# A change to a kernel

A Trainium2 kernel in Tile for eight cores. Each change is traced through the code before it is run; then its result is given, and at the end why.

## The inputs

From the reference program:

~~~python
kernel_name = 'mk_xattn_ffn_d2_seqx_r8_1b7051'
~~~

The reference program's inputs, by name, type and shape, before any split over the cores:

~~~text
x: bfloat16 [4, 512, 128]
ctx_1024: bfloat16 [4, 32, 128]
L0_xattn_Wq: bfloat16 [128, 128]
L0_xattn_bq: bfloat16 [128]
L0_xattn_Wk: bfloat16 [128, 128]
L0_xattn_bk: bfloat16 [128]
L0_xattn_Wv: bfloat16 [128, 128]
L0_xattn_bv: bfloat16 [128]
L0_xattn_Wo: bfloat16 [128, 128]
L0_xattn_bo: bfloat16 [128]
L0_ffn_We: bfloat16 [8, 128, 128]
L0_ffn_be: bfloat16 [8, 128]
L0_ffn_Wg: bfloat16 [128, 8]
L0_ffn_bg: bfloat16 [8]
L1_xattn_conv_w: bfloat16 [4, 128, 128]
L1_xattn_conv_b: bfloat16 [128]
L1_ffn_w_router: bfloat16 [8, 128]
L1_ffn_w1: bfloat16 [8, 128, 176]
L1_ffn_w2: bfloat16 [8, 176, 128]
L1_ffn_w3: bfloat16 [8, 128, 176]
~~~

## The kernel

This version passes the check below.

~~~python
import numpy as np
import concourse.bass as bass
from concourse import mybir
from concourse.libnrt import PhysicalAddress, get_dma_mask_from_physical, logical_to_physical_core_id
BF = mybir.dt.bfloat16
F32 = mybir.dt.float32
HF = mybir.dt.float16
ALU = mybir.AluOpType
ACTF = mybir.ActivationFunctionType
AX = mybir.AxisListType
EPS = 1e-5
STR = [1, 2, 4, 5, 6, 8, 9]
def input_shard_spec():
    return {
        "x": (("core_a", "core_b"), "hbm", None),
        "ctx_1024": (("core_a", "core_b"), None, None),
    }
def _tables():
    p = np.arange(128)
    eye = np.eye(128, dtype=np.float32)
    h = np.arange(16)
    mk = ((p[:, None] // 8) == h[None, :]).astype(np.float32)
    mv = (h[None, None, :] == 4 * np.arange(4)[None, :, None] + (p[:, None, None] // 32)).astype(np.float32)
    ob = np.repeat(mv, 8, axis=2).reshape(128, 512)
    base = np.concatenate([eye, mk, ob], axis=1)
    ns = -((np.arange(512)[None, :] // 32) == h[:, None]).astype(np.float32)
    lo = np.zeros((128, 14), np.float32)
    for i, c in enumerate(STR):
        e = (128 * c) // 176
        lo[:, i] = (128 * c + p) < 176 * (e + 1)
        lo[:, 7 + i] = 1 - lo[:, i]
    tau = 4 * (p % 32) + p // 32
    par = []
    for pid in range(8):
        hh = pid % 2
        s = 8 if hh == 0 else 32
        sa = (p[:, None] == p[None, :] + s).astype(np.float32)
        sb = (p[:, None] == p[None, :] + s - 128).astype(np.float32)
        e2 = np.zeros((128, 128), np.float32)
        e1 = np.zeros((128, 128), np.float32)
        if hh == 1:
            e2[np.arange(32), 96 + np.arange(32)] = 1.0
        else:
            e1[np.arange(8), 120 + np.arange(8)] = 1.0
        par.append(np.concatenate([sa, sb, e2, e1, lo, eye[:, tau]], axis=1))
    return base.astype(np.float16), ns.astype(np.float16), np.stack(par).astype(np.float16)
def kernel(tc, ins, outs):
    nc = tc.nc
    out = outs[0]
    base_np, ns_np, par_np = _tables()
    base_d = nc.inline_tensor(base_np, name="cbase")
    ns_d = nc.inline_tensor(ns_np, name="cnsel")
    par_d = nc.inline_tensor(par_np, name="cpar")
    V, S, T, G = nc.vector, nc.scalar, nc.tensor, nc.gpsimd
    with (
        tc.sbuf_pool(name="cst", bufs=1) as cp,
        tc.psum_pool(name="psa", bufs=4) as psa,
        tc.psum_pool(name="psb", bufs=3) as psb,
        tc.psum_pool(name="psf", bufs=1) as psf,
        tc.manual_schedule(engines={mybir.EngineType.Activation, mybir.EngineType.DVE, mybir.EngineType.PE}),
    ):
        def bankA(j, name, shape, dt=F32):
            return psa.tile(shape, dt, name=f"{name}{j}", tag="A")
        def bankB(j, name, shape, dt=F32):
            return psb.tile(shape, dt, name=f"{name}{j}", tag="B")
        warm = psf.tile([128, 512], F32, name="warm")
        def fill(cols):
            while cols > 0:
                n = min(cols, 512)
                T.matmul(warm[:, 0:n], lhsT=zt[:, 0:128], rhs=zt[:, 0:n], start=True, stop=True)
                cols -= n
        def sb(name, shape, dt=HF):
            return cp.tile(shape, dt, name=name)
        S.preload_act_table_set("natural_log_exp_and_others")
        def ld(name, shape, src, dt=BF, eng=nc.sync):
            t = cp.tile(shape, dt, name=name)
            eng.dma_start(out=t[:], in_=src)
            return t
        xin = ld("xin", [128, 2, 128], ins["x"].rearrange("b (j p) d -> p (b j) d", p=128))
        base = ld("base", [128, 656], base_d[:, :], HF)
        eye = base[:, 0:128]
        mk = base[:, 128:144]
        ob = base[:, 144:656].rearrange("p (g c) -> p g c", g=4)
        ctx = ld("ctx", [32, 128], ins["ctx_1024"].rearrange("b k d -> (b k) d"))
        wk_ = ld("Wk", [128, 128], ins["L0_xattn_Wk"][:, :])
        wq_ = ld("Wq", [128, 128], ins["L0_xattn_Wq"][:, :])
        nsel_t = ld("nsel", [16, 512], ns_d[:, :], HF)
        nsel = nsel_t[:].rearrange("p (g c) -> p g c", g=4)
        wv_ = ld("Wv", [128, 128], ins["L0_xattn_Wv"][:, :])
        wo_ = ld("Wo", [128, 128], ins["L0_xattn_Wo"][:, :])
        wg = ld("Wg", [128, 8], ins["L0_ffn_Wg"][:, :])
        we = ld("We", [128, 8, 128], ins["L0_ffn_We"].rearrange("e d o -> d e o"))
        cw = ld("cw", [128, 4, 128], ins["L1_xattn_conv_w"].rearrange("k d o -> d k o"))
        wr8 = ld("wr8", [8, 128], ins["L1_ffn_w_router"][:, :])
        w1 = ld("w1", [128, 8, 176], ins["L1_ffn_w1"].rearrange("e d h -> d e h"))
        w3 = ld("w3", [128, 8, 176], ins["L1_ffn_w3"].rearrange("e d h -> d e h"))
        w2 = ld("w2", [128, 11, 128], ins["L1_ffn_w2"].rearrange("e h d -> (e h) d").rearrange("(c p) d -> p c d", p=128))
        w1f = w1[:].rearrange("p e h -> p (e h)")
        w3f = w3[:].rearrange("p e h -> p (e h)")
        def ldrow(name, n, src):
            return ld(name, [1, n], src, eng=nc.gpsimd)
        bk = ldrow("bk", 128, ins["L0_xattn_bk"].rearrange("(o d) -> o d", o=1))
        bq = ldrow("bq", 128, ins["L0_xattn_bq"].rearrange("(o d) -> o d", o=1))
        bv = ldrow("bv", 128, ins["L0_xattn_bv"].rearrange("(o d) -> o d", o=1))
        bo = ldrow("bo", 128, ins["L0_xattn_bo"].rearrange("(o d) -> o d", o=1))
        be = ld("be", [8, 128], ins["L0_ffn_be"][:, :], eng=nc.gpsimd)
        bg = ldrow("bg", 8, ins["L0_ffn_bg"].rearrange("(o d) -> o d", o=1))
        cb = ldrow("cb", 128, ins["L1_xattn_conv_b"].rearrange("(o d) -> o d", o=1))
        pid = nc.gpsimd.partition_id()
        par = sb("par", [128, 654])
        nc.gpsimd.dma_start(out=par[:], in_=par_d[bass.ds(pid, 1), :, :].rearrange("a p c -> p (a c)"))
        sha = par[:, 0:128]
        shb = par[:, 128:256]
        e2 = par[0:32, 256:384]
        e1 = par[0:8, 384:512]
        eyeq = par[:, 526:654]
        ptid = nc.tensor.partition_id()
        zt = sb("zt", [128, 512], BF)
        V.memset(zt[:], 0.0)
        fill(1664)
        ones = sb("ones", [1, 128])
        V.memset(ones[:], 1.0)
        epst = sb("epst", [128, 1], F32)
        V.memset(epst[:], EPS)
        mhalf = sb("mhalf", [128, 1], F32)
        V.memset(mhalf[:], -0.5)
        recv = sb("recv", [8, 9, 128])
        V.memset(recv[:, 8, :], 0.0)
        def ln_stats(src, nm):
            st = sb(nm + "st", [128, 6], F32)
            V.bn_stats(out=st[:], in_=src)
            mvt = sb(nm + "mv", [128, 2], F32)
            V.bn_aggr(out=mvt[:], in_=st[:])
            return mvt
        def ln_rstd(mvt, nm, pool=False):
            rs = sb(nm + "rs", [128, 1], F32)
            if pool:
                G.tensor_tensor(out=rs[:], in0=mvt[:, 1:2], in1=epst[:], op=ALU.add)
                G.tensor_tensor(out=rs[:], in0=rs[:], in1=mhalf[:], op=ALU.pow)
                return rs
            lv = sb(nm + "lv", [128, 1], F32)
            S.activation(lv[:], mvt[:, 1:2], ACTF.Ln, bias=epst[:, 0:1])
            S.activation(rs[:], lv[:], ACTF.Exp, scale=-0.5)
            return rs
        def ln_apply(src, mvt, rs, nm, eng=V):
            xn = sb(nm + "xn", [128, 128])
            eng.tensor_scalar(out=xn[:], in0=src, scalar1=mvt[:, 0:1], scalar2=rs[:, 0:1], op0=ALU.subtract, op1=ALU.mult)
            return xn
        def transp(j, xn, nm, eng=V):
            pt = bankB(j, nm + "pt", [128, 128], HF)
            T.transpose(pt[:], xn[:], eye)
            t = sb(nm + "T", [128, 128])
            if eng is V:
                V.tensor_copy(t[:], pt[:])
            else:
                S.copy(t[:], pt[:])
            return t
        def kv_setup():
            ctp = bankB(0, "ctp", [128, 4, 32])
            T.matmul(ctp[:], lhsT=ctx[:], rhs=eye[0:32, 0:32].unsqueeze(1).to_broadcast([32, 4, 32]), start=True, stop=True)
            yield
            ctxT = sb("ctxT", [128, 128])
            V.tensor_copy(ctxT[:], ctp[:].rearrange("p a k -> p (a k)"))
            kp = bankB(1, "kp", [128, 32])
            T.matmul(kp[:], lhsT=wk_[:], rhs=ctxT[:, 0:32], start=True, stop=False)
            T.matmul(kp[:], lhsT=bk[:], rhs=ones[:, 0:32], start=False, stop=True)
            yield
            kf = sb("kf", [128, 16, 32])
            V.tensor_tensor(out=kf[:], in0=kp[:].unsqueeze(1).to_broadcast([128, 16, 32]),
                            in1=mk.unsqueeze(2).to_broadcast([128, 16, 32]), op=ALU.mult)
            W["kf"] = kf
            yield
            vp = bankB(1, "vp", [128, 128])
            T.matmul(vp[:], lhsT=ctxT[:], rhs=wv_[:], start=True, stop=False)
            T.matmul(vp[:], lhsT=ones[:], rhs=bv[:], start=False, stop=True)
            yield
            vb = sb("vb", [128, 4, 128])
            V.tensor_tensor(out=vb[:], in0=vp[:].unsqueeze(1).to_broadcast([128, 4, 128]), in1=ob, op=ALU.mult)
            W["vb"] = vb
            yield
        W = {}
        x2 = [None, None]
        ln3 = [None, None]
        def weighted(j, nm, yb, w):
            ya = sb(f"{nm}ya{j}", [128, 4, 128])
            yc = [sb(f"{nm}yc{j}{i}", [128, 2, 128]) for i in range(2)]
            for e in range(4):
                S.activation(ya[:, e, :], yb[0][:, e, :], ACTF.Copy, scale=w[:, e:e + 1])
            for i in range(2):
                V.tensor_tensor(out=yc[i][:], in0=yb[1][:, 2 * i:2 * i + 2, :], in1=w[:, 4 + 2 * i:6 + 2 * i].unsqueeze(2).to_broadcast([128, 2, 128]), op=ALU.mult)
            return [ya[:, 0, :], ya[:, 1, :], yc[0][:, 0, :], yc[0][:, 1, :], ya[:, 2, :], yc[1][:, 0, :], yc[1][:, 1, :], ya[:, 3, :]]
        def accum(acc, parts, last):
            for i, r in enumerate(parts):
                T.matmul(acc[:], lhsT=eye, rhs=r, start=(i == 0), stop=False)
            T.matmul(acc[:], lhsT=last[0][:], rhs=last[1][:], start=False, stop=True)
        def layer0(j):
            xj = xin[:, j, :]
            mvt = ln_stats(xj, f"a{j}")
            yield
            rs = ln_rstd(mvt, f"a{j}")
            xn = ln_apply(xj, mvt, rs, f"a{j}")
            yield
            xnT = transp(j, xn, f"a{j}", V if j == 0 else S)
            yield
            qp = bankB(j, "qp", [128, 128])
            T.matmul(qp[:], lhsT=bq[:], rhs=ones[:], start=True, stop=False)
            T.matmul(qp[:], lhsT=wq_[:], rhs=xnT[:], start=False, stop=True)
            qT = sb(f"qT{j}", [128, 128])
            S.copy(qT[:], qp[:])
            yield
            kf = W["kf"]
            sp = bankA(j, "sp", [128, 16, 32])
            T.matmul(sp[:].rearrange("p h k -> p (h k)"), lhsT=qT[:], rhs=kf[:].rearrange("p h k -> p (h k)"), start=True, stop=True)
            m = sb(f"m{j}", [128, 16])
            V.tensor_reduce(out=m[:], in_=sp[:], axis=AX.X, op=ALU.max)
            yield
            stp = bankA(j, "stp", [128, 4, 128])
            for g in range(4):
                T.matmul(stp[:, g, :], lhsT=kf[:, 4 * g:4 * g + 4, :].rearrange("p h k -> p (h k)"), rhs=qT[:], start=(g == 0), stop=False)
            yield
            mtp = bankB(j, "mtp", [16, 128], HF)
            T.transpose(mtp[:], m[:], eye)
            mT = sb(f"mT{j}", [16, 128])
            V.tensor_copy(mT[:], mtp[:])
            yield
            for g in range(4):
                T.matmul(stp[:, g, :], lhsT=nsel[:, g, :], rhs=mT[:], start=False, stop=(g == 3))
            pT = sb(f"pT{j}", [128, 4, 128])
            S.activation(pT[:], stp[:], ACTF.Exp, scale=float(1.0 / np.sqrt(8.0)))
            yield
            nd = bankA(j, "nd", [128, 128])
            for g in range(4):
                T.matmul(nd[:], lhsT=ob[:, g, :], rhs=pT[:, g, :], start=(g == 0), stop=(g == 3))
            rl = sb(f"rl{j}", [128, 128], F32)
            S.activation(rl[:], nd[:], ACTF.Ln)
            rd = sb(f"rd{j}", [128, 128], F32)
            S.activation(rd[:], rl[:], ACTF.Exp, scale=-1.0)
            yield
            num = bankB(j, "num", [128, 128])
            for g in range(4):
                T.matmul(num[:], lhsT=W["vb"][:, g, :], rhs=pT[:, g, :], start=(g == 0), stop=(g == 3))
            yield
            ap = bankB(j, "ap", [128, 128])
            T.matmul(ap[:], lhsT=ones[:], rhs=bo[:], start=True, stop=False)
            oT = sb(f"oT{j}", [128, 128])
            V.tensor_tensor(out=oT[:], in0=num[:], in1=rd[:], op=ALU.mult)
            T.matmul(ap[:], lhsT=oT[:], rhs=wo_[:], start=False, stop=True)
            yield
            x1 = sb(f"x1{j}", [128, 128], F32)
            V.tensor_tensor(out=x1[:], in0=ap[:], in1=xj, op=ALU.add)
            mvt = ln_stats(x1[:], f"b{j}")
            yield
            rs = ln_rstd(mvt, f"b{j}")
            xn2 = ln_apply(x1[:], mvt, rs, f"b{j}")
            yield
            lp = bankB(j, "lp", [128, 8])
            T.matmul(lp[:], lhsT=ones[:], rhs=bg[:], start=True, stop=False)
            xn2T = transp(j, xn2, f"b{j}", S if j == 0 else V)
            yield
            T.matmul(lp[:], lhsT=xn2T[:], rhs=wg[:], start=False, stop=True)
            mx = sb(f"mx{j}", [128, 8], F32)
            V.max(mx[:], lp[:])
            nl = sb(f"nl{j}", [128, 1], F32)
            V.tensor_scalar(out=nl[:], in0=mx[:, 0:1], scalar1=-1.0, scalar2=None, op0=ALU.mult)
            ex = sb(f"ex{j}", [128, 8], F32)
            S.activation(ex[:], lp[:], ACTF.Exp, bias=nl[:, 0:1])
            yield
            yb = [bankA(j, f"y{hb}", [128, 4, 128]) for hb in range(2)]
            for hb in range(2):
                T.matmul(yb[hb][:], lhsT=xn2T[:], rhs=we[:, 4 * hb:4 * hb + 4, :], start=True, stop=True)
            yield
            w = sb(f"gw{j}", [128, 8], F32)
            sm = sb(f"sm{j}", [128, 1], F32)
            V.scalar_tensor_tensor(out=w[:], in0=lp[:], scalar=mx[:, 1:2], in1=ex[:], op0=ALU.is_ge, op1=ALU.mult, accum_out=sm[:])
            w16 = sb(f"w16{j}", [128, 8])
            G.tensor_copy(w16[:], w[:])
            rsm = sb(f"rsm{j}", [128, 1], F32)
            V.reciprocal(rsm[:], sm[:])
            yield
            evac = weighted(j, "a", yb, w)
            yield
            wtp = bankB(j, "wtp", [8, 128])
            T.matmul(wtp[:], lhsT=w16[:], rhs=eye, start=True, stop=True)
            wT = sb(f"wT{j}", [8, 128])
            V.tensor_copy(wT[:], wtp[:])
            yield
            yp = bankB(j, "yp", [128, 128])
            accum(yp, evac, last=(wT, be))
            yield
            x2j = sb(f"x2{j}", [128, 128], F32)
            V.scalar_tensor_tensor(out=x2j[:], in0=yp[:], scalar=rsm[:, 0:1], in1=x1[:], op0=ALU.mult, op1=ALU.add)
            x2[j] = x2j
            mvt = ln_stats(x2j[:], f"c{j}")
            yield
            rs = ln_rstd(mvt, f"c{j}")
            ln3[j] = ln_apply(x2j[:], mvt, rs, f"c{j}")
            yield
        def interleave(*gens):
            gens = list(gens)
            while gens:
                for g in list(gens):
                    try:
                        next(g)
                        fill(FILL)
                    except StopIteration:
                        gens.remove(g)
        G0, G1, GK = layer0(0), layer0(1), kv_setup()
        wr = sb("wr", [128, 8])
        c3T = sb("c3T", [128, 8, 4])
        def router():
            wrp = bankB(1, "wrp", [128, 8])
            T.matmul(wrp[:], lhsT=wr8[:], rhs=eye[0:8, 0:8], start=True, stop=True)
            S.copy(wr[:], wrp[:])
        def conv1():
            c3p = bankB(0, "c3p", [128, 32], HF)
            T.transpose(c3p[:], ln3[0][0:32, :], eye[0:32, 0:32])
            S.copy(c3T[:].rearrange("p r k -> p (r k)"), c3p[:])
        def steps(seq):
            for t in seq.split():
                if t == "0":
                    next(G0)
                elif t == "1":
                    next(G1)
                elif t == "k":
                    next(GK)
                elif t == "r":
                    router()
                elif t == "c":
                    conv1()
                else:
                    fill(int(t))
        steps("0 1 k 800 k 0 1")
        steps("0 k 1 320 0 k 128")
        steps("0 1 256 0 0 k 128 1 0 1 384 r 1")
        steps("0 1 0 384 0 128 1 1 0 256 1")
        steps("0 640 0 512 1 384 0 0 256 1 0 1 256 1 0 1 1 0 0 1 384 0 1 1")
        steps("512 0 c 512 1 640 1")
        w2x = sb("w2x", [128, 14, 128], BF)
        mlo = sb("mlo", [128, 14], F32)
        G.tensor_copy(mlo[:], par[:, 512:526])
        for i, c in enumerate(STR):
            for k in (0, 7):
                G.tensor_scalar(out=w2x[:, i + k, :], in0=w2[:, c, :], scalar1=mlo[:, i + k:i + k + 1], scalar2=None, op0=ALU.mult)
        cvp = bankB(0, "cvp", [8, 128])
        T.matmul(cvp[:], lhsT=ones[:, 0:8], rhs=cb[:], start=True, stop=False)
        for k in range(4):
            T.matmul(cvp[:], lhsT=c3T[:, :, k], rhs=cw[:, k, :], start=False, stop=(k == 3))
        comp = sb("comp", [8, 128])
        S.copy(comp[:], cvp[:])
        rcv = recv[:, 0:8, :]
        with tc.collective(replica_groups=[list(range(8))], shared_outs=[rcv], sems=1) as cc:
            inc = cc.remote_dma_broadcast_einops(rcv, comp[:], remote_sem=cc.sems[0], repeat="R p f -> S p R f")
            cc.wait_inc(cc.sems[0], inc, acquire=[rcv])
        mine = [sb(f"mine{j}", [128, 128], BF) for j in (0, 1)]
        every = [sb(f"every{k}", [32, n, 512], BF) for k, n in enumerate((8, 4, 4))]
        for k in range(3):
            G.memset(every[k][:].rearrange("p r f -> p (r f)").bitcast(F32), 0.0)
        ces = [(c, e) for e in range(8) for c in range(11) if 176 * e < 128 * (c + 1) and 176 * (e + 1) > 128 * c]
        class L1:
            def __init__(t, j):
                t.j = j
            def x3_(t):
                j = t.j
                shp = bankB(j, "shp", [128, 128])
                T.matmul(shp[:], lhsT=sha, rhs=ln3[j][:], start=True, stop=False)
                if j == 0:
                    T.matmul(shp[:], lhsT=shb, rhs=ln3[1][:], start=False, stop=True)
                else:
                    T.matmul(shp[:], lhsT=e2, rhs=ctx[:], start=False, stop=False)
                    T.matmul(shp[:], lhsT=e1, rhs=recv[:, bass.ds(ptid + 1, 1), :].rearrange("p a d -> p (a d)"), start=False, stop=True)
                t.x3 = sb(f"x3{j}", [128, 128], F32)
                V.tensor_tensor(out=t.x3[:], in0=shp[:], in1=x2[j][:], op=ALU.add)
            def bn(t):
                t.stt = sb(f"d{t.j}st", [128, 6], F32)
                V.bn_stats(out=t.stt[:], in_=t.x3[:])
            def ag(t):
                j = t.j
                t.mv = sb(f"d{j}mv", [128, 2], F32)
                V.bn_aggr(out=t.mv[:], in_=t.stt[:])
                t.rs = ln_rstd(t.mv, f"d{j}", pool=(j == 1))
                if j == 0:
                    S.preload_act_table_set("silu_and_others")
            def xn(t):
                t.xn4 = ln_apply(t.x3[:], t.mv, t.rs, f"d{t.j}", V if t.j == 0 else G)
            def xt(t):
                t.xT = transp(t.j, t.xn4, f"d{t.j}", V if t.j == 0 else S)
            def lg(t):
                t.lp = bankB(t.j, "l4p", [128, 8])
                T.matmul(t.lp[:], lhsT=t.xT[:], rhs=wr[:], start=True, stop=True)
            def gate1(t):
                j = t.j
                t.mx = sb(f"mx4{j}", [128, 8], F32)
                V.max(t.mx[:], t.lp[:])
                t.df = sb(f"df4{j}", [128, 8], F32)
                V.tensor_scalar(out=t.df[:], in0=t.lp[:], scalar1=t.mx[:, 0:1], scalar2=None, op0=ALU.subtract)
                t.mk = sb(f"mk4{j}", [128, 8], F32)
                V.tensor_scalar(out=t.mk[:], in0=t.lp[:], scalar1=t.mx[:, 1:2], scalar2=None, op0=ALU.is_ge)
                t.th = sb(f"th4{j}", [128, 8], F32)
                S.activation(t.th[:], t.df[:], ACTF.Tanh, scale=0.5)
            def gate2(t):
                j = t.j
                t.dn = sb(f"dn4{j}", [128, 8], F32)
                G.tensor_scalar(out=t.dn[:], in0=t.th[:], scalar1=-1.0, scalar2=1.0, op0=ALU.mult, op1=ALU.add)
                t.up = sb(f"up4{j}", [128, 8], F32)
                G.tensor_scalar(out=t.up[:], in0=t.th[:], scalar1=1.0, scalar2=None, op0=ALU.add)
            def gate2r(t):
                V.reciprocal(t.dn[:], t.dn[:])
            def gate3(t):
                j = t.j
                t.ex = sb(f"ex4{j}", [128, 8], F32)
                t.sm = sb(f"sm4{j}", [128, 1], F32)
                V.scalar_tensor_tensor(out=t.ex[:], in0=t.up[:], scalar=1.0, in1=t.dn[:], op0=ALU.mult, op1=ALU.mult, accum_out=t.sm[:])
                t.wu = sb(f"gu4{j}", [128, 8], F32)
                G.tensor_tensor(out=t.wu[:], in0=t.mk[:], in1=t.ex[:], op=ALU.mult)
            def gate3r(t):
                t.rsm = sb(f"rsm4{t.j}", [128, 1], F32)
                V.reciprocal(t.rsm[:], t.sm[:])
                t.w = sb(f"gw4{t.j}", [128, 8], F32)
                G.tensor_scalar(out=t.w[:], in0=t.wu[:], scalar1=t.rsm[:, 0:1], scalar2=None, op0=ALU.mult)
            def x3c(t):
                t.x3h = sb(f"x3h{t.j}", [128, 128])
                (G if t.j == 0 else V).tensor_copy(t.x3h[:], t.x3[:])
            def h(t, gi):
                a, b = GR[gi]
                if gi == 0:
                    t.sl = [sb(f"sl{t.j}{g}", [128, 4, 128], BF) for g in range(3)]
                    t.vv = [sb(f"vv{t.j}{g}", [128, 4, 128], BF) for g in range(3)]
                    t.hb = {}
                h1 = bankA(t.j, f"h1_{a}_", [128, 4, 128])
                for c in range(a, b):
                    T.matmul(h1[:, c - a, :], lhsT=w1f[:, 128 * c:128 * c + 128], rhs=t.xT[:], start=True, stop=True)
                h3 = bankA(t.j, f"h3_{a}_", [128, 4, 128])
                for c in range(a, b):
                    T.matmul(h3[:, c - a, :], lhsT=w3f[:, 128 * c:128 * c + 128], rhs=t.xT[:], start=True, stop=True)
                t.hb[gi] = (h1, h3)
            def silu(t, gi):
                a, b = GR[gi]
                S.activation(t.sl[gi][:, 0:b - a, :], t.hb[gi][0][:, 0:b - a, :], ACTF.Silu)
            def mul(t, gi):
                a, b = GR[gi]
                V.tensor_tensor(out=t.vv[gi][:, 0:b - a, :], in0=t.hb[gi][1][:, 0:b - a, :], in1=t.sl[gi][:, 0:b - a, :], op=ALU.mult)
            def z(t, e0, e1_):
                if e0 == 0:
                    t.yb = [None, None]
                for e in range(e0, e1_):
                    if e % 4 == 0:
                        t.yb[e // 4] = bankB(t.j, f"z{e // 4}_", [128, 4, 128])
                    cs = [c for (c, ee) in ces if ee == e]
                    for i, c in enumerate(cs):
                        if c not in STR:
                            r = w2[:, c, :]
                        else:
                            lo = (128 * c) // 176 == e
                            r = w2x[:, STR.index(c) + (0 if lo else 7), :]
                        T.matmul(t.yb[e // 4][:, e % 4, :], lhsT=t.vv[c // 4][:, c % 4, :], rhs=r, start=(i == 0), stop=(i == len(cs) - 1))
            def evA(t, e0):
                if e0 == 0:
                    t.ya = [sb(f"bya{t.j}{i}", [128, 2, 128]) for i in range(2)]
                for e in (e0, e0 + 1):
                    S.activation(t.ya[e // 2][:, e % 2, :], t.yb[0][:, e, :], ACTF.Copy, scale=t.w[:, e:e + 1])
            def evD(t):
                t.yc = [sb(f"byc{t.j}{i}", [128, 2, 128]) for i in range(2)]
                for i in range(2):
                    V.tensor_tensor(out=t.yc[i][:], in0=t.yb[1][:, 2 * i:2 * i + 2, :], in1=t.w[:, 4 + 2 * i:6 + 2 * i].unsqueeze(2).to_broadcast([128, 2, 128]), op=ALU.mult)
            def acc(t):
                parts = [q[i][:, k, :] for i in range(2) for q in (t.ya, t.yc) for k in range(2)]
                parts = [t.x3h[:]] + parts
                t.op = bankA(t.j, "op", [128, 128])
                for n, r in enumerate(parts):
                    T.matmul(t.op[:], lhsT=eyeq, rhs=r, start=(n == 0), stop=(n == 8))
            def fin(t):
                V.tensor_copy(mine[t.j][:], t.op[:])
        GR = [(0, 4), (4, 8), (8, 11)]
        t0, t1 = L1(0), L1(1)
        t0.x3_()
        t0.x3c()
        t0.bn()
        t0.ag()
        fill(512)
        t1.x3_()
        t0.xn()
        fill(896)
        t1.bn()
        t0.xt()
        t1.ag()
        fill(256)
        t0.lg()
        t0.h(0)
        t0.silu(0)
        t0.h(1)
        t1.xn()
        t0.silu(1)
        t0.gate1()
        t1.x3c()
        t0.mul(0)
        t0.gate2()
        t1.xt()
        t0.h(2)
        t0.mul(1)
        t0.gate2r()
        t1.lg()
        t0.silu(2)
        t0.gate3()
        t1.h(0)
        t0.mul(2)
        t1.silu(0)
        t1.gate1()
        t1.gate2()
        t0.gate3r()
        t0.z(0, 4)
        t1.h(1)
        t1.mul(0)
        t1.gate2r()
        t1.silu(1)
        t0.z(4, 8)
        t0.evA(0)
        t1.h(2)
        t1.gate3()
        t1.mul(1)
        t1.silu(2)
        t0.evA(2)
        t1.gate3r()
        t0.evD()
        t1.mul(2)
        t1.z(0, 4)
        t0.acc()
        t1.evA(0)
        t0.fin()
        t1.z(4, 8)
        t1.evA(2)
        t1.evD()
        t1.acc()
        t1.fin()
        quads = out.rearrange("b (h j p i) d -> p (b h) j (i d)", h=2, j=2, i=4)
        with tc.collective(replica_groups=[list(range(8))], shared_outs=[e[:] for e in every], sems=3) as cc:
            for arm in tc.SwitchCoreId([mybir.EngineType.Pool], n=128):
                rank = arm.logical % 8
                phys = [logical_to_physical_core_id(arm.logical - rank + r, 0) for r in range(8)]
                masks = [get_dma_mask_from_physical(p, phys[0]) for p in phys]
                dst = PhysicalAddress.from_phys(phys[0], node_id=0)
                for j in (0, 1):
                    k = 0 if j == 0 else 1 if rank < 4 else 2
                    for i in range(4):
                        cc.remote_dma(every[k][:, rank - (0, 0, 4)[k], 128 * i:128 * i + 128], mine[j][32 * i:32 * i + 32, :],
                                      remote_sem=cc.sems[k], pid=dst.pnc, routing_id=dst.rid, dma_engine_mask=masks[rank])
                if rank == 0:
                    for k, (a, b) in enumerate(((0, 8), (0, 4), (4, 8))):
                        cc.wait_inc(cc.sems[k], 4 * sum(bin(m).count("1") for m in masks[a:b]), acquire=[every[k][:]])
        nc.sync.dma_start(out=quads[:, :, 0, :], in_=every[0][:])
        nc.sync.dma_start(out=quads[:, 0:4, 1, :], in_=every[1][:])
        nc.sync.dma_start(out=quads[:, 4:8, 1, :], in_=every[2][:])
~~~

## The check

Each version is built for the chip and then run in the instruction-level simulator with its race detector on. The run must end, and the outputs must be finite and agree with the reference within bounds. A version can fail by a data race, a semaphore race, a deadlock, NaN or inf, wrong values, a read of memory that it has not written, or a refusal by the build. The simulator fills memory that was never written with NaN and refuses most reads of bytes that still belong to an earlier tile. Tile gives a tile its slot at its first write; tiles of one tag take their slots in the order in which the code first writes them, while other ready work may be reordered; a deadlock over slots is found when the kernel is built.

## Change 1, to the kernel above

~~~diff
--- before.py
+++ after.py
@@ -359,6 +359,7 @@
         class L1:
             def __init__(t, j):
                 t.j = j
+                t.parts = [None] * 8
             def x3_(t):
                 j = t.j
                 shp = bankB(j, "shp", [128, 128])
@@ -441,10 +442,16 @@
                 V.tensor_tensor(out=t.vv[gi][:, 0:b - a, :], in0=t.hb[gi][1][:, 0:b - a, :], in1=t.sl[gi][:, 0:b - a, :], op=ALU.mult)
             def z(t, e0, e1_):
                 if e0 == 0:
-                    t.yb = [None, None]
+                    t.yb = [None] * 8
                 for e in range(e0, e1_):
                     if e % 4 == 0:
-                        t.yb[e // 4] = bankB(t.j, f"z{e // 4}_", [128, 4, 128])
+                        bank = bankB(t.j, f"z{e // 4}_", [128, 4, 128])
+                        t.yb[e:e + 4] = [(bank, i) for i in range(4)]
+                    if t.j == 1 and e == 6:
+                        t.yb[6] = (bankB(1, "z6_", [128, 1, 128]), 0)
+                    if t.j == 1 and e == 7:
+                        t.yb[7] = (bankA(1, "z7_", [128, 1, 128]), 0)
+                    yb, i0 = t.yb[e]
                     cs = [c for (c, ee) in ces if ee == e]
                     for i, c in enumerate(cs):
                         if c not in STR:
@@ -452,19 +459,29 @@
                         else:
                             lo = (128 * c) // 176 == e
                             r = w2x[:, STR.index(c) + (0 if lo else 7), :]
-                        T.matmul(t.yb[e // 4][:, e % 4, :], lhsT=t.vv[c // 4][:, c % 4, :], rhs=r, start=(i == 0), stop=(i == len(cs) - 1))
-            def evA(t, e0):
-                if e0 == 0:
-                    t.ya = [sb(f"bya{t.j}{i}", [128, 2, 128]) for i in range(2)]
-                for e in (e0, e0 + 1):
-                    S.activation(t.ya[e // 2][:, e % 2, :], t.yb[0][:, e, :], ACTF.Copy, scale=t.w[:, e:e + 1])
-            def evD(t):
-                t.yc = [sb(f"byc{t.j}{i}", [128, 2, 128]) for i in range(2)]
-                for i in range(2):
-                    V.tensor_tensor(out=t.yc[i][:], in0=t.yb[1][:, 2 * i:2 * i + 2, :], in1=t.w[:, 4 + 2 * i:6 + 2 * i].unsqueeze(2).to_broadcast([128, 2, 128]), op=ALU.mult)
+                        T.matmul(yb[:, i0, :], lhsT=t.vv[c // 4][:, c % 4, :], rhs=r, start=(i == 0), stop=(i == len(cs) - 1))
+            def ev1(t, e):
+                y = sb(f"bya{t.j}{e}", [128, 128])
+                yb, i = t.yb[e]
+                return y, yb[:, i, :], t.w[:, e:e + 1]
+            def evA(t, e0, n=2):
+                for e in range(e0, e0 + n):
+                    y, z_, w_ = t.ev1(e)
+                    S.activation(y[:], z_, ACTF.Copy, scale=w_)
+                    t.parts[e] = y[:]
+            def evD(t, e0, n=2):
+                if n == 1:
+                    y, z_, w_ = t.ev1(e0)
+                    V.tensor_scalar(out=y[:], in0=z_, scalar1=w_, scalar2=None, op0=ALU.mult)
+                    t.parts[e0] = y[:]
+                    return
+                yb, i = t.yb[e0]
+                y = sb(f"byc{t.j}{e0}", [128, 2, 128])
+                V.tensor_tensor(out=y[:], in0=yb[:, i:i + 2, :], in1=t.w[:, e0:e0 + 2].unsqueeze(2).to_broadcast([128, 2, 128]), op=ALU.mult)
+                t.parts[e0] = y[:, 0, :]
+                t.parts[e0 + 1] = y[:, 1, :]
             def acc(t):
-                parts = [q[i][:, k, :] for i in range(2) for q in (t.ya, t.yc) for k in range(2)]
-                parts = [t.x3h[:]] + parts
+                parts = [t.x3h[:]] + [t.parts[e] for e in ((0, 1, 4, 5, 2, 3, 6, 7) if t.j == 0 else range(8))]
                 t.op = bankA(t.j, "op", [128, 128])
                 for n, r in enumerate(parts):
                     T.matmul(t.op[:], lhsT=eyeq, rhs=r, start=(n == 0), stop=(n == 8))
@@ -520,7 +537,8 @@
         t1.silu(2)
         t0.evA(2)
         t1.gate3r()
-        t0.evD()
+        t0.evD(4)
+        t0.evD(6)
         t1.mul(2)
         t1.z(0, 4)
         t0.acc()
@@ -528,7 +546,9 @@
         t0.fin()
         t1.z(4, 8)
         t1.evA(2)
-        t1.evD()
+        t1.evD(4)
+        t1.evA(7, 1)
+        t1.evD(6, 1)
         t1.acc()
         t1.fin()
         quads = out.rearrange("b (h j p i) d -> p (b h) j (i d)", h=2, j=2, i=4)
~~~

### Trace

**Step 1. The diff, hunk by hunk.**
- `__init__`: adds `t.parts = [None] * 8`, host-side only.
- `z`: `t.yb` becomes eight `(tile, index)` pairs. For `t.j == 1`, expert 6 gets a new tag-B tile `z6_1` and expert 7 a new tag-A tile `z7_1`, both `[128, 1, 128]` F32. The matmul target becomes `yb[:, i0, :]`.
- `ev1`/`evA`/`evD`: the fp16 evacuation tiles become `bya{j}{e}` `[128, 128]` and `byc{j}{e0}` `[128, 2, 128]`. `evD(.., 1)` is a VectorE `tensor_scalar`.
- `acc`: the parts after `t.x3h` come from `t.parts`; j = 1 uses the order 0..7.
- Schedule, t0: `evD()` becomes `evD(4)`, `evD(6)`.
- Schedule, t1: `evD()` becomes `evD(4)`, `evA(7, 1)`, `evD(6, 1)`.

**Step 2. `z` by hand for j = 0.** `z(0,4)` sets `t.yb = [None] * 8`. At e = 0, `t.yb[0:4]` becomes `(z0_0, 0..3)`. `z(4,8)` does not reset the list; at e = 4, `t.yb[4:8]` becomes `(z1_0, 0..3)`. At e = 5, `yb, i0 = z1_0, 1`, which equals the old `e % 4`. The inner `for i, c` does not disturb `i0`, and the comprehension's `i` is local to it. The targets are unchanged.

**Step 3. `z` by hand for j = 1.** e = 0..3 go to `z0_1`, blocks 0..3. e = 4 creates `z1_1`, and e = 4, 5 write its blocks 0 and 1. At e = 6 the pair is replaced by `(z6_1, 0)` before `yb, i0 = t.yb[e]`; e = 7 likewise becomes `(z7_1, 0)`. Blocks 2 and 3 of `z1_1` are never written. Does anything read them? The only reader of `z1_1` is `t1.evD(4)`, with `yb[:, i:i + 2, :]` and i = 0, so blocks 0 and 1 only. No NaN bytes are touched.

**Step 4. Accumulation bits.** Each expert's chunk list comes from `ces`: e = 0 uses c = 0, 1 (columns 0..175), e = 6 uses c = 8, 9 (1056..1231), e = 7 uses c = 9, 10 (1232..1407). Each group starts with `start=(i == 0)` and ends before the next expert starts. The Trainium skill's PSUM page says a `first_mm` clears the bits of the whole 2 KiB bank but not the data. With groups run in sequence, finished blocks 0 and 1 keep their sums when a later group starts. For j = 1, experts 6 and 7 now have banks of their own; elsewhere each group ends before the next expert starts, so no two groups are open in one bank. The selection `STR.index(c)` is untouched: c = 9 is in `STR`, and (128·9)//176 = 6, so e = 6 takes the low mask and e = 7 the high one.

**Step 5. Tag B slots, three.** The last first writes, in order: `l4p1`, `z0_0`, `z1_0`, `z0_1`, `z1_1`, `z6_1`. Is there a cycle because the added tile needs a slot whose reader comes later?
- `z1_1` needs one slot: `z0_0` is finished by `t0.evA(0)` and `t0.evA(2)`, both issued before `t1.z(4, 8)`.
- `z6_1` needs another: `z1_0` is finished by `t0.evD(4)` and `t0.evD(6)`, both issued before `t1.z(0, 4)`.
- `z0_1` holds the third, read by `t1.evA(0)` and, after `z(4, 8)` in the code, by `t1.evA(2)`. Neither new tile needs that slot.

At `z6_1` the live tiles are `z0_1`, `z1_1`, `z6_1`: three of three. No cycle forms, with nothing to spare.

**Step 6. Tag A slots, four.** Number the t0 `h` tiles 0..5 and the t1 `h` tiles 6..11. Then `op0` is 12, `z7_1` is 13, `op1` is 14.
- `op0` can use the slot of 8 (`h1_4_1`), freed by `t1.silu(1)`, issued earlier.
- `z7_1` can use that of 9 (`h3_4_1`), freed by `t1.mul(1)`, issued before `t0.evA(2)`.
- `op1` can use that of 10 (`h1_8_1`), freed by `t1.silu(2)`.

Every reader named lies earlier in the code than the PE write that waits on it. The inputs of those readers come from still earlier PE work, so the three in-order queues cannot wait in a ring. PSUM stays at 4 + 3 + 1 = 8 banks.

**Step 7. Engine order at the tail.** DVE: `t0.fin`, `t1.evD(4)`, `t1.evD(6, 1)`, `t1.fin`. ACT: `t1.evA(2)`, `t1.evA(7, 1)`. PE: `t0.acc`, `t1.z(4, 8)`, `t1.acc`. `t0.fin` waits on `t0.acc`, whose parts come from `t0.evA` and `t0.evD`, issued before it. `t1.evD(4)` waits on `z1_1` matmuls that sit behind `t0.acc`; `t1.acc` waits on evacuations that all precede it. The chain only points backwards.

**Step 8. Bank collisions.** ACT now reads `z7_1` while DVE may read `z6_1` or `z1_1`. Could they meet in a bank? Two live tiles never share a bank under Tile, and these three are distinct tiles. `op1` shares no live bank either: its slot comes after the last reader. The collision rule for one bank and quadrant is therefore not met. DVE's `evD(4)` may start once e = 5 is done while PE writes e = 6 and 7 elsewhere, which is evidently the purpose.

**Step 9. Operand rules.** `tensor_scalar` reads one PSUM tensor in F32, with the `[128, 1]` F32 pointer scalar `t.w[:, 6:7]`, and writes fp16 to SBUF. One PSUM tensor input is allowed, and the narrow write goes to SBUF, so the PSUM 4-byte write rule does not apply. `evA` keeps the same ACTIVATE Copy with a pointer scale. `t.w` comes from `t1.gate3r()` on Pool, issued before `t1.evA(0)`; Tile orders that read after the write.

**Step 10. `parts` and names.** j = 0: `evA(0)`, `evA(2)` fill 0..3, `evD(4)`, `evD(6)` fill 4..7. j = 1: 0..3, then 4, 5, then 7, then 6. No `None` reaches `acc`. The list has 1 + 8 = 9 entries, so `stop=(n == 8)` falls on the last. The old j = 0 order was ya[0], yc[0], ya[1], yc[1], that is 0,1,4,5,2,3,6,7, which the tuple repeats. j = 1 only reorders a sum. The names `bya00..03`, `bya10..13`, `bya16`, `bya17`, `byc04`, `byc06`, `byc14` are all distinct, so no single-buffer slot is shared. SBUF per partition: 8 × 256 B per j, as before.

**Step 11. After the change.** `fin` still writes `mine[j]` in full, and the exchange with its `wait_inc` counts is untouched.

**Step 12. Weighing.** No fault was found. The riskiest new access is the write of `z6_1`, which fills tag B completely; it is closed by `t0.evD(6)` standing ahead of `t1.z(4, 8)`, which frees `z1_0`. The forecast is that the kernel builds, runs to its end and matches the reference.

Verdict before the run: it passes the check (chance of passing: 94 in 100).

### Result

The version passed the check.

## Why change 1 passed

A near version deadlocked:

~~~text
concourse.bass_interp.DeadlockException: Deadlock detected!
Tile z0_0_656 (needed by I-664, InstMatmult from kernel.py::461) is waiting for a slot of tag 'B' of pool 'psb' (bufs=3); all of that tag's slots are held by z0_0_653, z0_0_654, z0_0_655.
If the tiles on a line above must be live at the same time, raise bufs= for their tag or give some of them another tag.
Core 0, ins I-665, InstMatmult from kernel.py::461 deadlocked waiting for instruction I-664, InstMatmult from kernel.py::461 to start in instruction I-665
Core 0, ins I-667, InstMatmult from kernel.py::432 deadlocked waiting for instruction I-665, InstMatmult from kernel.py::461 to start in instruction I-667
[cut]
~~~

From that version to this one:

~~~diff
--- before.py
+++ after.py
@@ -446,9 +446,10 @@
                 for e in range(e0, e1_):
                     if e % 4 == 0:
-                        t.yb[e:e + 4] = [(bankB(t.j, f"z{e // 4}_", [128, 4, 128]), i) for i in range(4)]
+                        bank = bankB(t.j, f"z{e // 4}_", [128, 4, 128])
+                        t.yb[e:e + 4] = [(bank, i) for i in range(4)]
                     if t.j == 1 and e == 6:
-                        t.yb[6] = (bankB(1, "z6_", [128, 128]).unsqueeze(1), 0)
+                        t.yb[6] = (bankB(1, "z6_", [128, 1, 128]), 0)
                     if t.j == 1 and e == 7:
-                        t.yb[7] = (bankA(1, "z7_", [128, 128]).unsqueeze(1), 0)
+                        t.yb[7] = (bankA(1, "z7_", [128, 1, 128]), 0)
                     yb, i0 = t.yb[e]
                     cs = [c for (c, ee) in ces if ee == e]
~~~

The easiest break is in the slots of tag B, `psb` with `bufs=3`. The new `z` must hand four experts one bank, and the lines that do so are `bank = bankB(t.j, f"z{e // 4}_", [128, 4, 128])` followed by `t.yb[e:e + 4] = [(bank, i) for i in range(4)]`: one `bankB` call, four references.

In the near version `bankB` stood inside the comprehension and was called four times, so each expert had its own tile. Experts 0, 1 and 2 then took z0_0_653, z0_0_654 and z0_0_655, and expert 3's first matmul, I-664, waited for z0_0_656. I-665 waits behind it, as does I-667, whose file line differs; it is likely the `t1.h(1)` matmul that follows `t0.z(0, 4)`.

The held tiles are freed by `t0.evA(0)` and `t0.evA(2)`. On ACT, `t0.evA(0)` stands behind `t1.silu(1)`, which needs `t1.h(1)` from PE, so likely the ring closes there.

The rule, from the message, is that a tag's live tiles may not exceed its `bufs`. The passing version keeps it: at `z6_1` the tag holds `z0_1`, `z1_1` and `z6_1`, because `t0.evD(4)` and `t0.evD(6)` already stand before `t1.z(0, 4)`. The `.unsqueeze(1)` lines also differ, but the message stops in `z0_0` and does not reach them; their effect alone is not run.

On a chip. No chip run of this version is shown, and a pass in the simulator leaves that open.

The trace in hindsight. The forecast was right. Step 5 decided it: it counts one `z0_0` and one `z1_0` in tag B and finds three of three slots at `z6_1`, each new tile having an earlier reader that frees a slot. Step 2 supplies the base, `t.yb[0:4]` as `(z0_0, 0..3)`, though it does not remark that a single `bankB` call is what makes this true. The pass settles, for the build, that the tight tag B of step 5 and the tag-A tiles `z7_1` and `op1` of step 6 bring no deadlock over slots.

To carry over. When a change turns one PSUM tile into a list of references, count how often the allocating call runs: a call inside a comprehension makes a tile per element, and here four exceed `bufs=3` before any reader can free one.
